# A change to a kernel

A Trainium2 kernel in raw Bass. Each change is traced through the code before it is run; then its result is given, and at the end why.

## The inputs

From the reference program:

~~~python
kernel_name = 'mk_seq_preln_d1_jaxref_r4_29c9e0'
_drawn_inputs = setup_inputs
def setup_inputs(seed: int=0):
    np.random.seed(seed)
    _w = jnp.asarray
    def _L0_attn_setup():
        import jax, jax.numpy as jnp
        import numpy as np
        NUM_HEADS = 16
        def _l2_normalize_complex(z):
            n = jnp.sqrt(jnp.sum(jnp.abs(z) ** 2, axis=-1, keepdims=True))
            return z / n
        key = jax.random.key(seed)
        k1, k2, k3, k4 = jax.random.split(key, 4)
        B, S, D = (4, 1024, 512)
        scale = 1.0 / np.sqrt(D)
        return {'x': jax.random.normal(k1, (B, S, D), dtype=jnp.float32), 'W_q': jax.random.normal(k2, (D, D), dtype=jnp.float32) * scale, 'W_kv': jax.random.normal(k3, (D, D), dtype=jnp.float32) * scale, 'W_o': jax.random.normal(k4, (D, D), dtype=jnp.float32) * scale}
    _L0_attn_in = _L0_attn_setup()
    def _L0_ffn_setup():
        import jax, jax.numpy as jnp
        import numpy as np
        B, S, H, I = (1, 64, 512, 1536)
        def _quantized_matmul(x, w, scale):
            wq = w.astype(jnp.float8_e4m3fn).astype(x.dtype)
            y = jnp.einsum('bsi,io->bso', x, wq)
            return y * scale
        key = jax.random.key(seed)
        ks = jax.random.split(key, 7)
        return {'x': jax.random.normal(ks[0], (B, S, H), dtype=jnp.float32), 'gate_w': jax.random.normal(ks[1], (H, I), dtype=jnp.float32) * 0.02, 'up_w': jax.random.normal(ks[2], (H, I), dtype=jnp.float32) * 0.02, 'down_w': jax.random.normal(ks[3], (I, H), dtype=jnp.float32) * 0.02, 'gate_scale': jax.random.uniform(ks[4], (I,), dtype=jnp.float32, minval=0.5, maxval=1.5), 'up_scale': jax.random.uniform(ks[5], (I,), dtype=jnp.float32, minval=0.5, maxval=1.5), 'down_scale': jax.random.uniform(ks[6], (H,), dtype=jnp.float32, minval=0.5, maxval=1.5)}
    _L0_ffn_in = _L0_ffn_setup()
    _d = {'L0_attn_x': _L0_attn_in['x'], 'L0_attn_W_q': _L0_attn_in['W_q'], 'L0_attn_W_kv': _L0_attn_in['W_kv'], 'L0_attn_W_o': _L0_attn_in['W_o'], 'L0_ffn_gate_w': _L0_ffn_in['gate_w'], 'L0_ffn_up_w': _L0_ffn_in['up_w'], 'L0_ffn_down_w': _L0_ffn_in['down_w'], 'L0_ffn_gate_scale': _L0_ffn_in['gate_scale'], 'L0_ffn_up_scale': _L0_ffn_in['up_scale'], 'L0_ffn_down_scale': _L0_ffn_in['down_scale']}
    _x0 = _d['L0_attn_x']
    _d['L0_attn_x'] = jax.random.normal(jax.random.fold_in(jax.random.key(seed), 1), (4, 512, 512), dtype=_x0.dtype)
    del _x0
    return _d
def setup_inputs(seed=0):
    import zlib
    import numpy as np
    out = dict(_drawn_inputs(seed))
    spreads = {}
    factors = {}
    for name, (base, spread) in spreads.items():
        noise = np.random.default_rng([zlib.crc32(name.encode()), seed]).standard_normal(out[name].shape)
        drawn = base * np.exp(spread * noise) if base else spread * noise
        out[name] = jnp.asarray(drawn.astype(out[name].dtype))
    for name, factor in factors.items():
        out[name] = (out[name] * factor).astype(out[name].dtype)
    return out
~~~

## The kernel

This version passes the check below. Parts that the changes do not touch are left out, as marked.

~~~python
import numpy as np
import concourse.bass as bass
from concourse import mybir
from contextlib import ExitStack
F32 = mybir.dt.float32
F32R = mybir.dt.float32r
F16 = mybir.dt.float16
BF16 = mybir.dt.bfloat16
U16 = mybir.dt.uint16
ALU = mybir.AluOpType
ACT = mybir.ActivationFunctionType
AX = mybir.AxisListType
P = 128
NB = 4
NT = 4
KT = 4
D = 512
NI = 12
# ... lines 19 to 21 left out
def constants():
# ... lines 23 to 35 left out
        inv[r, r] = np.concatenate([ire, iim], 1)
    ident = np.eye(P)
    tri = np.triu(np.ones((P, P)))
# ... lines 39 to 72 stand in the diff
    order += [("tri", 0, 0), ("tri", 0, 1)] + [("wo", j) for j in range(KT)]
    order += [("pT", 0, 0), ("tri", 0, 2), ("tri", 0, 3), ("pT", 0, 1), ("o", 0, 0), ("pT", 0, 2), ("o", 0, 1),
              ("pT", 0, 3), ("o", 0, 2), ("o", 0, 3), ("hT", 0, 0), ("hT", 0, 1), ("qk", 1, 0, 0), ("hT", 0, 2),
              ("hT", 0, 3), ("qk", 1, 0, 1)]
    first = len(order)
    for b in range(1, NB):
# ... lines 79 to 82 left out
        for t in range(NT):
            order += ([("o", b, t - 1)] if t else []) + [("pT", b, t)] + ([("tri", b, t + 1)] if t < NT - 1 else [])
        order += [("o", b, 3), ("hT", b, 0), ("hT", b, 1), ("hT", b, 2), ("hT", b, 3)]
    at, before, last = {}, {}, {}
    for n, piece in enumerate(order):
        at[piece] = n % 8 if n < first else n % 2
        before[piece] = last.get(at[piece])
        last[at[piece]] = piece
    leaves = {}
    for n, piece in enumerate(order[:first]):
        leaves[n % 8] = piece
    return at, before, leaves
def build(nc, x, xT, w_q, w_kv, woT, gate_w, up_w, down_w, gs_d, us_d, ds_d, cst_d, cst2_d, out):
    ctx = ExitStack()
    with ctx:
        def sb(name, shape, dt):
            return ctx.enter_context(nc.sbuf_tensor(name, shape, dt))
        def sem(name):
            return ctx.enter_context(nc.semaphore(name))
        cst = sb("cst", [P, 256], F32)
        gu = sb("gu", [P, 3, 8, 512], F16)
        dw = sb("dw", [P, NI, 512], F32R)
        wf = sb("wf", [P, 2, 2, KT, 512], F32R)
        wo = sb("wo", [P, 2, KT, 512], F32R)
        xTr = sb("xTr", [P, 2, 512], F32)
        xTs = sb("xTs", [P, 2, KT, 512], F32R)
        qk = sb("qk", [P, NT, 2, 512], F32)
        ks = sb("ks", [P, 2, NT, 512], F16)
        tu = sb("tu", [P, 2, 512], F32)
        pT = sb("pT", [P, 2, 512], F32R)
        h = sb("h", [P, 2, NT, 512], F32)
        hT = sb("hT", [P, 2, 2, KT, 512], F16)
        fu = sb("fu", [P, 2, 2, 512], F32R)
        sl = sb("sl", [P, 2, 512], F32)
        ff = sb("ff", [P, 2, 512], F32)
        ds = sb("ds", [P, 512], F32)
        gs = sb("gs", [P, NI], F32)
# ... lines 120 to 131 stand in the diff
        wst = sb("wst", [P, 8, 6], F32)
        wmv = sb("wmv", [P, 8, 2], F32)
# ... lines 134 to 137 left out
        stage = hT[:, 1, :, :, :].rearrange("p a k n -> p (a k n)").bitcast(F32).rearrange("p (s n) -> p s n", s=4)
        raw = [hT[:, 0, :, :, :].rearrange("p a k n -> p (a k n)").bitcast(F32).rearrange("p (s n) -> p s n", s=4),
               gu[:, 1, :, :].rearrange("p k n -> p (k n)").bitcast(F32).rearrange("p (s n) -> p s n", s=4)]
        woR = gu[:, 2, :, :].rearrange("p k n -> p (k n)").bitcast(F32).rearrange("p (s n) -> p s n", s=4)
        def bank(name):
            return ctx.enter_context(nc.psum_tensor(name, [P, 512], F32))
        bd = [bank(f"bd{i}") for i in range(NT)]
        bg, bu = bank("bg"), bank("bu")
        ba = [bank("ba0"), bank("ba1")] + [bg, bu] + bd
        s_fold, s_qk, s_tri, s_pT, s_o, s_hT = (sem("pe_" + n) for n in ("fold", "qk", "tri", "pT", "o", "hT"))
# ... lines 148 to 158 stand in the diff
        d_x1 = [sem(f"d_xT0_{k}") for k in range(KT)]
        d_xtr = [sem(f"d_xtr{k}") for k in range(2)]
        d_x = [[sem(f"d_x{s}{t}") for t in range(NT)] for s in range(2)]
        d_o = [[sem(f"d_o{s}{t}") for t in range(NT)] for s in range(2)]
# ... lines 163 to 187 stand in the diff
            return norms(b)[t // 2 if b == 0 else 0]
        def emptied(piece):
            kind, *at = piece
            if kind == "fold":
                return v_wf, 4 * at[0] + at[1] + 1
            if kind == "wo":
                return a_wolo, at[0] + 1
            if kind == "qk":
                return a_cp, 8 * at[0] + 2 * at[1] + at[2] + 1
            return {"tri": v_U, "pT": v_pT, "o": v_h, "hT": v_hT}[kind], 4 * at[0] + at[1] + 1
        def tail_value(i, t):
            order = [(0, 0), (1, 0), (0, 1), (2, 0), (1, 1), (3, 0), (2, 1), (3, 1)]
            return 4 * (NB * NI - 2) + order.index((t, i - NI + 2)) + 1
        def d_done(n, t):
            return 4 * n + t + 1 if n < NB * NI - 2 else tail_value(n % NI, t)
# ... lines 203 to 205 left out
        pTs = [pT[:, :, :], fu[:, 0, :, :], fu[:, 1, :, :]]
        def fu_at(n):
            return pT[:, :, :] if n == NB * NI - 1 else fu[:, n % 2, :, :]
# ... lines 209 to 219 left out
        def x_low_done(b, k):
            if b == 0:
                return (p_x, k + 1) if k < 2 else (v_x, k - 1)
            return p_x, 2 + 4 * (b - 1) + k + 1
        def vacant(e, piece):
            if BEFORE[piece] is not None:
                e.wait_ge(*emptied(BEFORE[piece]))
        def pe_fold(e, w):
            for f in range(KT):
# ... lines 229 to 232 left out
                for k in range(KT):
# ... lines 234 to 239 left out
                    if f == KT - 1:
                        m.then_inc(s_fold, 1)
        def pe_qk(e, b, t, w):
            i = AT["qk", b, t, w]
            vacant(e, ("qk", b, t, w))
            for k in range(KT):
                for part_x, part_w in ((0, 0), (0, 1), (1, 0)):
                    if part_x == part_w and t == 0:
                        e.wait_ge(*x_low_done(b, k))
# ... lines 249 to 253 left out
        def pe_tri(e, b, t):
# ... lines 255 to 258 left out
            if b == 0 and t == 0:
                e.wait_ge(a_tr, 1)
# ... lines 261 to 272 left out
        def pe_o(e, b, t):
            i = AT["o", b, t]
            src = pTs[pT_at(b, t)]
# ... lines 276 to 279 left out
            for j in range(KT):
                for part_p, part_w in ((0, 0), (0, 1), (1, 0)):
                    m = e.matmul(ba[i][:, :], src[:, part_p, P * j:P * j + P], wo[:, part_w, j, :],
# ... lines 283 to 291 left out
        def pe_wo_high(e, j):
# ... lines 293 to 297 left out
            e.matmul(ba[i][:, :], inv, woR[:, j, :], start=True, stop=True).then_inc(s_wohi, 1)
        def pe_wo_low(e, j):
            i = AT["wo", j]
            e.wait_ge(a_wohi, j + 1)
            e.matmul(ba[i][:, :], minus[:, :], wo[:, 0, j, :], start=False, stop=True,
                     skip_group_check=True).then_inc(s_wolo, 1)
        def pe_gate_up(e, b, i):
            c, col, n = i // 4, P * (i % 4), b * NI + i
# ... lines 306 to 313 stand in the diff
                elif w == 0:
                    e.wait_ge(a_silu, n)
                else:
                    e.wait_ge(v_f, n)
                for k in range(KT):
                    for part in range(2):
                        m = e.matmul(bk[:, :], gu[:, c, 4 * w + k, col:col + P], hT[:, b % 2, part, k, :],
                                     start=k == 0 and part == 0, stop=k == KT - 1 and part == 1)
                m.then_inc(s_u if w else s_g, 1)
        def pe_down_tile(e, b, i, t):
            n = b * NI + i
# ... lines 325 to 331 stand in the diff
                else:
                    e.wait_ge(v_y, 4 * (b - 1) + t + 1)
            for part in range(2):
                m = e.matmul(bd[t][:, :], fu_at(n)[:, part, P * t:P * t + P], dw[:, i, :],
                             start=i == 0 and part == 0, stop=i == NI - 1 and part == 1)
            m.then_inc(s_d, 1)
        def pe_down(e, n):
            for t in range(NT):
                pe_down_tile(e, *divmod(n, NI), t)
        def tensor_program(e):
            pe_fold(e, 0)
            pe_fold(e, 1)
            for t in range(NT):
# ... lines 345 to 368 left out
            for b in range(NB):
                for i in range(NI):
                    n = b * NI + i
# ... lines 372 to 402 left out
            for t, i in ((0, NI - 2), (1, NI - 2), (0, NI - 1), (2, NI - 2), (1, NI - 1), (3, NI - 2), (2, NI - 1),
                         (3, NI - 1)):
                if (t, i) == (0, NI - 1):
                    e.wait_ge(v_fu, NB * NI)
# ... lines 407 to 411 left out
        def act_x(e, b, k):
# ... lines 413 to 415 left out
            e.activation(xTs[:, 0, k, :], x_part(b, k), ACT.Copy).then_inc(a_x, 1)
        def act_wf(e, w, k):
            e.wait_ge(s_fold, 4 * w + k + 1)
# ... lines 419 to 434 left out
        def act_sqrt1(e, b, ts):
            g = slice(ts[0], ts[-1] + 1)
            piece = n1_of(b, ts[0])
            e.wait_ge(v_n1, 8 * piece + 3)
            e.activation(Q[:, g, :], E[:, g, :], ACT.Sqrt).then_inc(a_rt1, 1)
        def act_sqrt2(e, b, ts):
            g = slice(ts[0], ts[-1] + 1)
            piece = n1_of(b, ts[0])
            e.wait_ge(v_n2, 5 * piece + 1)
            e.activation(E2[:, 1, g], E2[:, 0, g], ACT.Sqrt).then_inc(a_rt2, 1)
        def act_ks(e, b, t):
# ... lines 446 to 451 left out
            elif b > 1:
                e.wait_ge(s_tri, 4 * (b - 1) + t + 1)
            e.activation(ks[:, 0, t, :], qk[:, t, 1, :], ACT.Copy).then_inc(a_ks, 1)
        def act_row(e, b, t):
            if t == NT - 1:
# ... lines 457 to 461 left out
        def act_pT(e, b, t):
            slot = pT_at(b, t)
# ... lines 464 to 466 left out
            elif t == 3:
                e.wait_ge(s_o, 1)
            e.activation(pTs[slot][:, 0, :], ba[AT["pT", b, t]][:, :], ACT.Copy).then_inc(a_pT, 1)
        def act_hT(e, b, t):
            src = ba[AT["hT", b, t]][:, :].rearrange("p (k n) -> p k n", k=KT)
            e.wait_ge(s_hT, 4 * b + t + 1)
            if t == 0:
# ... lines 474 to 481 stand in the diff
        def act_silu(e, n):
            i = n % NI
            e.wait_ge(s_g, n + 1)
            if n == 0:
                e.wait_ge(d_sc, 48)
                e.wait_ge(s_wohi, KT)
            if n > 1:
                e.wait_ge(v_f, n - 1)
            e.activation(sl[:, n % 2, :], bg[:, :], ACT.Silu, scale=gs[:, i:i + 1]).then_inc(a_silu, 1)
        def act_fu(e, n):
            e.wait_ge(v_f, n + 1)
            if n < 2:
                e.wait_ge(s_o, 2 + n)
            elif n == NB * NI - 1:
                e.wait_ge(s_o, 4 * NB)
# ... lines 497 to 502 stand in the diff
            for j in range(KT):
                act_center(e, j)
            for k in range(KT):
                act_x(e, 0, k)
# ... lines 507 to 525 stand in the diff
                if j == 1:
                    act_sqrt1(e, 0, [2, 3])
                e.wait_ge(s_wohi, j + 1)
# ... lines 529 to 539 stand in the diff
            act_pT(e, 0, 3)
            act_sqrt2(e, 0, [0, 1])
            act_x(e, 1, 2)
            act_x(e, 1, 3)
            act_sqrt2(e, 0, [2, 3])
            act_hT(e, 0, 0)
            act_hT(e, 0, 1)
            act_qk(e, 1, 0, 0)
# ... lines 548 to 553 stand in the diff
                    act_silu(e, n)
                    if nxt < NB:
# ... lines 556 to 575 left out
                    if nxt < NB:
# ... lines 577 to 579 left out
                        if i == 2:
                            act_sqrt1(e, nxt, range(NT))
                        if 5 <= i <= 7:
                            act_row(e, nxt, i - 4)
                        if i == 9:
# ... lines 585 to 590 stand in the diff
            e.wait_ge(d_raw[j // KT][j % KT], 16)
            e.bn_stats(wst[:, j, :], raw[j // KT][:, j % KT, :]).then_inc(v_wst, 1)
# ... lines 593 to 595 left out
        def dve_less_w(e, j):
            e.wait_ge(v_wmv, j + 1)
            if j < KT:
                e.tensor_scalar(wmv[:, j, 1:2], wmv[:, j, 0:1], -1.0, None, ALU.mult).then_inc(v_cen, 1)
            else:
                rows = raw[1][:, j % KT, :]
                e.tensor_scalar(rows, rows, wmv[:, j, 0:1], None, ALU.subtract).then_inc(v_cst, 1)
        def dve_x_low(e, k):
            e.wait_ge(a_x, k + 1)
            e.tensor_tensor(xTs[:, 1, k, :], x_part(0, k), xTs[:, 0, k, :].bitcast(F32), ALU.subtract).then_inc(v_x, 1)
        def dve_wf(e, w, k):
# ... lines 607 to 640 stand in the diff
            e.wait_ge(a_sq, n + 1)
            e.tensor_reduce(S[:, t, NH * w:NH * w + NH], v, AX.X, ALU.add).then_inc(v_sum, 1)
# ... lines 643 to 647 left out
        def dve_norm_head(e, b, ts):
            g, n = slice(ts[0], ts[-1] + 1), len(ts)
            at = 8 * n1_of(b, ts[0])
            e.wait_ge(v_mv1, 2 * (4 * b + ts[-1]) + 2)
            e.tensor_scalar(E[:, g, 0], mv1[:, g, 1], EPS, None, ALU.add).then_inc(v_n1, 1)
            e.wait_ge(v_n1, at + 1)
            e.reciprocal(rv[:, g], E[:, g, 0]).then_inc(v_n1, 1)
            e.wait_ge(v_n1, at + 2)
            e.wait_ge(v_sum, 8 * b + 2 * ts[-1] + 2)
            e.tensor_tensor(E[:, g, 1:33], S[:, g, :], rv[:, g].unsqueeze(2).broadcast_to([P, n, 32]),
                            ALU.mult).then_inc(v_n1, 1)
        def dve_refine(e, sem_, at, e_ap, q_ap, y_ap, a_ap, out_ap):
            e.reciprocal(y_ap, q_ap).then_inc(sem_, 1)
            e.wait_ge(sem_, at + 1)
            e.scalar_tensor_tensor(out=a_ap, in0=y_ap, scalar=-0.5, in1=y_ap, op0=ALU.mult, op1=ALU.mult).then_inc(sem_, 1)
            e.wait_ge(sem_, at + 2)
            e.tensor_tensor(a_ap, a_ap, e_ap, ALU.mult).then_inc(sem_, 1)
            e.wait_ge(sem_, at + 3)
            e.scalar_tensor_tensor(out=out_ap, in0=a_ap, scalar=1.5, in1=y_ap, op0=ALU.add, op1=ALU.mult).then_inc(sem_, 1)
        def dve_norm_tail(e, b, ts):
            g, n = slice(ts[0], ts[-1] + 1), len(ts)
# ... lines 669 to 677 stand in the diff
            e.wait_ge(v_n1, 8 * n1_of(b, t) + 8)
            e.wait_ge(a_cp, 8 * b + 2 * t + w + 1)
            e.tensor_tensor(split_heads(qk[:, t, w, :]), split_heads(qk[:, t, w, :]), head_scale(t, w),
                            ALU.mult).then_inc(v_kn if w else v_qn, 1)
        def dve_product(e, b, t):
# ... lines 683 to 689 left out
            if b > 0 and t < NT - 1:
# ... lines 691 to 695 left out
            e.tensor_tensor(T, qn, bank_[:, :], ALU.mult).then_inc(v_T, 1)
            (q_re, q_im), (c_re, c_im) = split_parts(qn), split_parts(bank_[:, :])
            u_re, u_im = split_parts(U)
            e.tensor_tensor(u_re, q_re, c_im, ALU.mult).then_inc(v_T, 1)
            e.tensor_tensor(u_im, q_im, c_re, ALU.mult).then_inc(v_U, 1)
        def dve_pT(e, b, t):
            dst = pTs[pT_at(b, t)]
            e.wait_ge(a_pT, 4 * b + t + 1)
            e.tensor_tensor(dst[:, 1, :], ba[AT["pT", b, t]][:, :], dst[:, 0, :].bitcast(F32), ALU.subtract).then_inc(v_pT, 1)
        def dve_o(e, b, t):
# ... lines 706 to 709 left out
            e.tensor_tensor(hh, ba[AT["o", b, t]][:, :], hh, ALU.add).then_inc(v_h, 1)
# ... lines 711 to 714 left out
        def dve_ln2(e, b, ts):
            g = slice(ts[0], ts[-1] + 1)
            piece = n1_of(b, ts[0])
            e.wait_ge(v_mv2, 2 * (4 * b + ts[-1]) + 2)
            e.tensor_scalar(E2[:, 0, g], mv2[:, g, 1], EPS, None, ALU.add).then_inc(v_n2, 1)
            e.wait_ge(a_rt2, piece + 1)
            dve_refine(e, v_n2, 5 * piece + 1, E2[:, 0, g], E2[:, 1, g], E2[:, 2, g], E2[:, 3, g], E2[:, 4, g])
        def dve_hn(e, b, t):
            e.wait_ge(v_n2, 5 * n1_of(b, t) + 5)
            e.wait_ge(p_ks, 4 * b + NT)
            e.tensor_scalar(qk[:, t, 1, :], h[:, b % 2, t, :], mv2[:, t, 0:1], E2[:, 4, t:t + 1], ALU.subtract,
                            ALU.mult).then_inc(v_hn, 1)
        def dve_hT(e, b, t):
            src = ba[AT["hT", b, t]][:, :].rearrange("p (k n) -> p k n", k=KT)
            e.wait_ge(a_hT, 4 * b + t + 1)
            e.tensor_tensor(hT[:, b % 2, 1, :, P * t:P * t + P], src, hT[:, b % 2, 0, :, P * t:P * t + P],
                            ALU.subtract).then_inc(v_hT, 1)
        def dve_f(e, n):
            b, i = divmod(n, NI)
# ... lines 734 to 737 left out
            elif i in (1, 2) and b > 0:
                e.wait_ge(p_out, 4 * (b - 1) + 2 + i)
            e.scalar_tensor_tensor(out=ff[:, n % 2, :], in0=bu[:, :], scalar=us[:, i:i + 1], in1=sl[:, n % 2, :],
                                   op0=ALU.mult, op1=ALU.mult).then_inc(v_f, 1)
        def dve_fu(e, n):
            e.wait_ge(a_fu, n + 1)
            e.tensor_tensor(fu_at(n)[:, 1, :], ff[:, n % 2, :], fu_at(n)[:, 0, :].bitcast(F32),
                            ALU.subtract).then_inc(v_fu, 1)
# ... lines 746 to 749 left out
        def dve_scale_out(e, b, t):
            e.wait_ge(s_d, d_done(NI * b + NI - 1, t))
            if b < NB - 1:
                if t > 1:
                    e.wait_ge(p_out, 4 * b + t - 1)
                else:
                    e.wait_ge(v_fu, NI * (b + 1) + t)
            else:
                e.wait_ge(v_fu, NI * NB)
            e.tensor_tensor(y_at(b, t), bd[t][:, :], ds[:, :], ALU.mult).then_inc(v_y, 1)
        def vector_program(e):
            e.memset(Q[:, 0, 0:1], 1.0).then_inc(v_one, 1)
# ... lines 762 to 770 left out
            dve_less_w(e, 2 * KT - 1)
            dve_x_low(e, 2)
# ... lines 773 to 872 stand in the diff
                            dve_hT(e, nxt, 0)
                            dve_hT(e, nxt, 1)
# ... lines 875 to 890 stand in the diff
                        if i == 3:
                            dve_scale(e, nxt, 1, 1)
# ... lines 893 to 895 left out
                        if i == 4:
                            for t in range(1, NT):
# ... lines 898 to 900 left out
                        if i == 9:
                            dve_ln2(e, nxt, range(NT))
                            for t in range(NT):
# ... lines 904 to 911 stand in the diff
            for t in range(NT):
                dve_scale_out(e, NB - 1, t)
            for t in (3, 2):
                hh = h[:, (NB - 1) % 2, t, :]
                e.wait_ge(v_y, 4 * (NB - 1) + t + 1)
                e.tensor_tensor(hh, y_at(NB - 1, t), hh, ALU.add).then_inc(v_out, 1)
# ... lines 918 to 927 stand in the diff
                e.wait_ge(d_carry, 16 * (3 * (b - 1) + t))
                e.tensor_tensor(qk[0:1, t, 1, :], qk[0:1, t, 1, :], qk[0:1, t - 1, 1, :], ALU.add).then_inc(p_carry, 1)
            e.wait_ge(a_ks, 4 * b + t + 1)
            e.tensor_tensor(ks[:, 1, t, :], qk[:, t, 1, :], ks[:, 0, t, :], ALU.subtract).then_inc(p_ks, 1)
        def pool_product(e, b, t):
            n = 4 * b + t
            buf = tu if T_OWN[n] else ff
            qn = qk[:, t, 0, :]
            q_re, q_im = split_parts(qn)
            (t_re, t_im), (u_re, u_im) = split_parts(buf[:, 0, :]), split_parts(buf[:, 1, :])
            e.wait_ge(v_U, n + 1)
            e.tensor_tensor(q_re, t_re, t_im, ALU.subtract).then_inc(p_re, 1)
            e.tensor_tensor(q_im, u_re, u_im, ALU.add).then_inc(p_im, 1)
            e.wait_ge(p_re, n + 1)
            e.wait_ge(p_im, n + 1)
            e.tensor_copy(slot_0(qn), slot_0(buf[:, 0, :])).then_inc(p_z, 1)
        def pool_out(e, b, t):
            hh = h[:, b % 2, t, :]
            e.wait_ge(v_y, 4 * b + t + 1)
            e.tensor_tensor(hh, y_at(b, t), hh, ALU.add).then_inc(p_out, 1)
# ... lines 948 to 1002 stand in the diff
                    if b + 2 < NB and 6 <= i < 10:
                        pool_x(e, b + 2, i - 6)
            pool_out(e, NB - 1, 0)
            pool_out(e, NB - 1, 1)
        def sp_xT(e, b, k):
            src = xT[P * k:P * k + P, D * b:D * b + D]
            if b == 0:
                e.dma_start(h[:, 1, k, :], src).then_inc(d_x1[k], 16)
                return
            if b > 1 or k > 1:
                was = (b, k - 2) if k > 1 else (b - 1, k + 2)
                e.wait_ge(a_x, 4 * was[0] + was[1] + 1)
                e.wait_ge(*x_low_done(*was))
            e.dma_start(xTr[:, k % 2, :], src).then_inc(d_xtr[k % 2], 16)
# ... lines 1017 to 1037 stand in the diff
            else:
                e.wait_ge(p_out, 4 * b + t + 1)
            e.dma_start(out[D * b + P * t:D * b + P * t + P, :], h[:, b % 2, t, :]).then_inc(d_o[b % 2][t], 16)
        def sync_program(e):
            for w, src in ((0, w_q), (1, w_kv)):
                for f in range(KT):
                    e.dma_start(raw[w][:, f, :], src[P * f:P * f + P, :]).then_inc(d_raw[w][f], 16)
                    if w == 0 and f == 0:
# ... lines 1046 to 1084 stand in the diff
                        if b + 1 < NB:
                            sp_x(e, b + 1)
# ... lines 1087 to 1094 left out
            for t in range(NT):
                e.wait_ge(d_o[0][t], 16 * 2)
                e.wait_ge(d_o[1][t], 16 * 2)
        with nc.Block() as block:
            @block.sync
            def _(e):
                sync_program(e)
            @block.tensor
            def _(e):
                tensor_program(e)
            @block.scalar
            def _(e):
                scalar_program(e)
            @block.vector
            def _(e):
                vector_program(e)
            @block.gpsimd
            def _(e):
                gpsimd_program(e)
def kernel(L0_attn_x, L0_attn_W_q, L0_attn_W_kv, L0_attn_W_o, L0_ffn_gate_w, L0_ffn_up_w, L0_ffn_down_w,
# ... lines 1115 to 1119 left out
    arrays = {
# ... lines 1121 to 1127 left out
        "down_w": np.ascontiguousarray(L0_ffn_down_w),
        "gs": np.ascontiguousarray(np.asarray(L0_ffn_gate_scale).reshape(NI, P).T),
        "us": np.ascontiguousarray(np.asarray(L0_ffn_up_scale).reshape(NI, P).T),
# ... lines 1131 to 1141 left out
~~~

## The check

Each version is built for the chip and then run in the instruction-level simulator with its race detector on. The run must end, and the outputs must be finite and agree with the reference within bounds. A version can fail by a data race, a semaphore race, a deadlock, NaN or inf, wrong values, a read of memory that it has not written, or a refusal by the build. The simulator fills memory that was never written with NaN and refuses most reads of bytes that still belong to an earlier tile. The race detector takes semaphore waits and drains, with what follows from them, as order. Queue order serves between TensorE's matmuls and transposes, except in the row-tile case below; on another engine it does not order a compute instruction's write after an earlier compute instruction's read, whatever the distance. It also counts as data races, when nothing orders them, two engines on one PSUM bank and 32-partition quadrant, reads included; two matmuls from different row tiles of one tiling mode into one bank and quadrant; and two Pool instructions in which different Q7 cores both read or both write the same 16 partitions, the cores being counted from each operand's start partition. A wait on an engine's compute instruction covers its earlier compute instructions. Most reads of SBUF or PSUM bytes last written under another tensor's name are refused, padding included.

## Change 1, to the kernel above

~~~diff
--- before.py
+++ after.py
@@ -39,34 +39,10 @@
     ones = np.ones((P, P))
     return (np.concatenate([fwd, ident], 1).astype(np.float32),
             np.concatenate([inv, tri, ones], 1).astype(np.float32))
-ROUNDING = {
-    "a1": "eepep", "a2": "eepp", "a3": "ee", "a4": "pp", "a5": "e",
-    "p1": "e", "p2": "d", "p8": "p", "p9": "p", "p11": "e", "p12": "epd", "gu0": "epe", "split0": "ep", "end0": "ed",
-    "gu1": "pe", "q10": "eep", "q11": "peed", "split1": "e", "stats": "ppp", "end1": "epe", "gu2": "p", "q30": "ep",
-    "kv0": "ee", "end3": "p", "gu4": "p", "split4": "eed", "end4": "e", "kv1": "p", "end5": "e", "gu6": "ed",
-    "kv2": "p", "end6": "de", "gu7": "de", "kv3": "e", "split7": "p", "end7": "ep", "split8": "ep", "gu9": "p",
-}
-PLACES = (["a0", "a1", "a2", "a3", "a4", "a5", "p0", "p1", "p2", "p3", "p4", "p5", "p6", "p7", "p8", "p9", "p10",
-           "p11", "p12", "gu0", "split0", "end0", "gu1", "q10", "q11", "split1", "stats", "end1",
-           "gu2", "q30", "split2", "end2", "gu3", "kv0", "split3", "end3"]
-          + [f"{what}{i}" for i in (4,) for what in ("gu", "split", "end")]
-          + [name for i in (5, 6, 7) for name in (f"gu{i}", f"kv{i - 4}", f"split{i}", f"end{i}")]
-          + [f"{what}{i}" for i in range(8, NI) for what in ("gu", "split", "end")])
-def rounding_table(n_chunks):
-    steps, expos, rounds, on = {}, 0, 0, {}
-    for place in PLACES:
-        steps[place] = []
-        for what in ROUNDING.get(place, ""):
-            if what == "e":
-                if expos < n_chunks:
-                    steps[place].append(("e", expos))
-                    expos += 1
-            elif rounds < n_chunks:
-                steps[place].append((what, rounds))
-                on[rounds] = (what, sum(w == what for w, _ in on.values()) + 1)
-                rounds += 1
-    assert expos == rounds == n_chunks
-    return steps, on
+NPR = 18
+NEAR = 8
+SIZES = {0: (8, 9), 1: (9, 11), 2: (11, 12), 3: (12, 13), 4: (13, 14), 5: (14, 15), 6: (15, 16), 7: (16, 17), 8: (17, 18)}
+ROUNDS = {0: (7, 9), 1: (9, 10), 3: (12, 13), 4: (13, 14), 5: (14, 15), 6: (15, 16), 7: (16, 17), 8: (17, 18)}
 def tenancies():
     order = [("fold", w, k) for w in range(2) for k in range(KT)]
     order += [("qk", 0, t, w) for t in range(NT) for w in range(2)]
@@ -120,12 +96,12 @@
         us = sb("us", [P, NI], F32)
         tr16 = sb("tr16", [P, 2, P], F16)
         minus = sb("minus", [P, P], F32R)
-        mq = sb("mq", [P, 3, 512], BF16)
+        mq = sb("mq", [P, 2, 2, 512], BF16)
         bst = sb("bst", [P, 8, 6], F32)
         mv1 = sb("mv1", [P, NT, 2], F32)
         mv2 = sb("mv2", [P, NT, 2], F32)
         S = sb("S", [P, NT, 32], F32)
-        E, Q, y0, ya, yy = (sb(n, [P, NT, 33], F32) for n in ("E", "Q", "y0", "ya", "yy"))
+        E, Q, y0 = (sb(n, [P, NT, 33], F32) for n in ("E", "Q", "y0"))
         rv = sb("rv", [P, NT], F32)
         sc = sb("sc", [P, NT, 32], F32)
         E2 = sb("E2", [P, 5, NT], F32)
@@ -148,11 +124,12 @@
         s_g, s_u, s_d, s_wohi, s_wolo = (sem("pe_" + n) for n in ("g", "u", "d", "wohi", "wolo"))
         a_cen, a_wf, a_x, a_sq, a_cp, a_ks, a_row = (sem("act_" + n) for n in ("cen", "wf", "x", "sq", "cp", "ks", "row"))
         a_pT, a_hT, a_silu, a_fu, a_wohi, a_wolo = (sem("act_" + n) for n in ("pT", "hT", "silu", "fu", "wohi", "wolo"))
-        a_rt1, a_rt2, a_tr, a_minus = (sem("act_" + n) for n in ("rt1", "rt2", "tr", "minus"))
+        a_rt1, a_rt2, a_tr, a_minus, a_size = (sem("act_" + n) for n in ("rt1", "rt2", "tr", "minus", "size"))
         v_one, v_cen, v_cst, v_wf, v_x = (sem("dve_" + n) for n in ("one", "cen", "cst", "wf", "x"))
         v_sum, v_mv1, v_n1, v_kn, v_qn, v_T, v_U = (sem("dve_" + n) for n in ("sum", "mv1", "n1", "kn", "qn", "T", "U"))
         v_pT, v_h, v_mv2, v_n2, v_hn, v_hT = (sem("dve_" + n) for n in ("pT", "h", "mv2", "n2", "hn", "hT"))
-        v_f, v_fu, v_y, v_out, v_ex, v_rd, v_add = (sem("dve_" + n) for n in ("f", "fu", "y", "out", "ex", "rd", "add"))
+        v_f, v_fu, v_y, v_out, v_unit, v_add, v_rd = (
+            sem("dve_" + n) for n in ("f", "fu", "y", "out", "unit", "add", "rd"))
         v_wst, v_wmv = sem("dve_wst"), sem("dve_wmv")
         p_x, p_carry, p_ks, p_re, p_im, p_z, p_out, p_rd, p_add = (
             sem("pool_" + n) for n in ("x", "carry", "ks", "re", "im", "z", "out", "rd", "add"))
@@ -163,25 +140,31 @@
         d_st = [sem(f"d_st{s}") for s in range(4)]
         d_raw = [[sem(f"d_raw{w}{f}") for f in range(KT)] for w in range(2)]
         d_cst, d_cst2, d_wo, d_sc, d_carry = (sem("d_" + n) for n in ("cst", "cst2", "wo", "sc", "carry"))
-        chunks = []
+        pairs = []
         for c in range(3):
             for w, src in ((0, gate_w), (1, up_w)):
-                for k in range(KT):
-                    chunks.append((src[P * k:P * k + P, 512 * c:512 * c + 512], gu[:, c, 4 * w + k, :], c, None))
-            for i in range(4 * c, 4 * c + 4):
-                chunks.append((down_w[P * i:P * i + P, :], dw[:, i, :], c, i))
-        NC_ = len(chunks)
-        steps, rounded_on = rounding_table(NC_)
+                for k in (0, 2):
+                    pairs.append((src[P * k:P * k + 2 * P, 512 * c:512 * c + 512],
+                                  gu[:, c, 4 * w + k:4 * w + k + 2, :]))
+            for i in (4 * c, 4 * c + 2):
+                pairs.append((down_w[P * i:P * i + 2 * P, :], dw[:, i:i + 2, :]))
+        assert len(pairs) == NPR
         AT, BEFORE, LEAVES = tenancies()
+        def stage_at(n):
+            slot = 2 * (n % 4 if n < NEAR else n % 2)
+            return stage[:, slot:slot + 2, :] if slot < 4 else h[:, 1, slot - 4:slot - 2, :]
+        def stage_before(n):
+            if n < NEAR:
+                return (n - 4 if n > 3 else None), n // 4 + 1
+            return (n - 4 if n < NEAR + 2 else n - 2), (NEAR // 4 + (n - NEAR) // 2 + 1)
+        def size_at(n):
+            return mq[:, n % 2, :, :] if n % 6 > 3 else pairs[n][1].bitcast(BF16)
         def rounded(n):
-            what, count = rounded_on[n]
-            return (p_rd if what == "p" else v_rd), count
-        def rounded_all(ns):
-            on = {}
-            for n in ns:
-                what, count = rounded_on[n]
-                on[what] = max(on.get(what, 0), count)
-            return [(p_rd if what == "p" else v_rd, count) for what, count in on.items()]
+            if n in (10, 11):
+                return v_rd, n - 9
+            return p_rd, (n + 1 if n < 10 else n - 1)
+        def stage_landed(n):
+            return d_st[n % 4 if n < NEAR else n % 2], 16 * stage_before(n)[1]
         def norms(b):
             return [0, 1] if b == 0 else [b + 1]
         def n1_of(b, t):
@@ -306,8 +289,7 @@
             if i == 0:
                 e.wait_ge(v_hT, 4 * b + NT)
             if b == 0 and i % 4 == 0:
-                for s, value in rounded_all(range(12 * c, 12 * c + 8)):
-                    e.wait_ge(s, value)
+                e.wait_ge(*rounded(6 * c + 3))
             for w, bk in ((0, bg), (1, bu)):
                 if n == 0:
                     e.wait_ge(*emptied(LEAVES[2 + w]))
@@ -325,7 +307,7 @@
             if t == 0:
                 e.wait_ge(v_fu, n + 1)
                 if b == 0:
-                    e.wait_ge(*rounded(12 * (i // 4) + 8 + i % 4))
+                    e.wait_ge(*rounded(6 * (i // 4) + 4 + i % 4 // 2))
             if i == 0:
                 if b == 0:
                     e.wait_ge(*emptied(LEAVES[4 + t]))
@@ -474,8 +456,8 @@
                 if b == 0:
                     e.wait_ge(s_fold, 4)
                 elif b == 1:
-                    for s, value in rounded_all(range(NC_)):
-                        e.wait_ge(s, value)
+                    e.wait_ge(*rounded(11))
+                    e.wait_ge(*rounded(NPR - 1))
                 else:
                     e.wait_ge(s_u, NI * (b - 1))
             e.activation(hT[:, b % 2, 0, :, P * t:P * t + P], src, ACT.Copy).then_inc(a_hT, 1)
@@ -497,6 +479,15 @@
             else:
                 e.wait_ge(s_d, 4 * (n - 1))
             e.activation(fu_at(n)[:, 0, :], ff[:, n % 2, :], ACT.Copy).then_inc(a_fu, 1)
+        def act_size(e, n):
+            e.wait_ge(*stage_landed(n))
+            if n == 6:
+                e.wait_ge(s_fold, 8)
+            if n == 12:
+                e.wait_ge(s_wohi, KT)
+            if n % 6 > 3 and n > 5:
+                e.wait_ge(*rounded(n - 6))
+            e.activation(size_at(n), stage_at(n), ACT.Abs, scale=2.0 ** 20).then_inc(a_size, 1)
         def scalar_program(e):
             e.wait_ge(v_one, 1)
             e.activation(Q[:, 0, 1:2], Q[:, 0, 0:1], ACT.Sqrt)
@@ -507,19 +498,23 @@
             for w in range(2):
                 for k in range(KT):
                     act_wf(e, w, k)
+                act_size(e, w)
             act_qk(e, 0, 0, 0)
             act_qk(e, 0, 0, 1)
+            act_size(e, 2)
             e.wait_ge(d_cst, 16)
             e.activation(minus[:, :], ident, ACT.Copy, scale=-1.0).then_inc(a_minus, 1)
             e.wait_ge(d_cst2, 16)
             e.activation(tr16[:, :, :], cst2[:, 128:384].rearrange("p (a n) -> p a n", a=2), ACT.Copy).then_inc(a_tr, 1)
             act_qk(e, 0, 1, 0)
             act_qk(e, 0, 1, 1)
+            act_size(e, 3)
             act_sqrt1(e, 0, [0, 1])
             act_qk(e, 0, 2, 0)
             act_qk(e, 0, 2, 1)
             act_ks(e, 0, 0)
             act_ks(e, 0, 1)
+            act_size(e, 4)
             act_qk(e, 0, 3, 0)
             act_qk(e, 0, 3, 1)
             for j in range(KT):
@@ -529,11 +524,13 @@
                 e.activation(wo[:, 0, j, :], ba[AT["wo", j]][:, :], ACT.Copy).then_inc(a_wohi, 1)
             act_ks(e, 0, 2)
             act_ks(e, 0, 3)
+            act_size(e, 5)
             act_pT(e, 0, 0)
             for j in range(KT):
                 e.wait_ge(s_wolo, j + 1)
                 e.activation(wo[:, 1, j, :], ba[AT["wo", j]][:, :], ACT.Copy).then_inc(a_wolo, 1)
             act_pT(e, 0, 1)
+            act_size(e, 6)
             act_pT(e, 0, 2)
             act_x(e, 1, 0)
             act_x(e, 1, 1)
@@ -548,6 +545,7 @@
             act_hT(e, 0, 2)
             act_hT(e, 0, 3)
             act_qk(e, 1, 0, 1)
+            act_size(e, 7)
             for b in range(NB):
                 for i in range(NI):
                     n, nxt = b * NI + i, b + 1
@@ -585,6 +583,9 @@
                             act_sqrt2(e, nxt, range(NT))
                         if i == 10:
                             act_hT(e, nxt, 2)
+                    if b == 0 and i in SIZES:
+                        for pair in range(*SIZES[i]):
+                            act_size(e, pair)
                     if b + 2 < NB and 6 <= i < 10:
                         act_x(e, b + 2, i - 6)
         def dve_stats_w(e, j):
@@ -607,34 +608,14 @@
             e.wait_ge(a_wf, 4 * w + k + 1)
             e.tensor_tensor(wf[:, w, 1, k, :], ba[AT["fold", w, k]][:, :], wf[:, w, 0, k, :].bitcast(F32),
                             ALU.subtract).then_inc(v_wf, 1)
-        def dve_expo(e, n):
-            m = mq[:, n % 3, :]
-            top = stage[:, n % 4, :].bitcast(U16).rearrange("p (n t) -> p n t", t=2)[:, :, 1]
-            e.wait_ge(d_st[n % 4], 16 * (n // 4 + 1))
-            if n >= 3:
-                e.wait_ge(*rounded(n - 3))
-            e.tensor_scalar(m.bitcast(U16), top, 0x7F80, 0x0040, ALU.bitwise_and, ALU.bitwise_or).then_inc(v_ex, 1)
-            e.wait_ge(v_ex, 2 * n + 1)
-            e.tensor_scalar(m, m, 1.5 * 2.0 ** -6, 2.0 ** 20, ALU.max, ALU.mult).then_inc(v_ex, 1)
-        def round_chunk(e, n):
-            what, count = rounded_on[n]
-            _, dst, c, i = chunks[n]
-            added, done = (p_add, p_rd) if what == "p" else (v_add, v_rd)
-            piece, m = stage[:, n % 4, :], mq[:, n % 3, :]
-            e.wait_ge(v_ex, 2 * n + 2)
-            e.tensor_tensor(piece, piece, m, ALU.add).then_inc(added, 1)
-            e.wait_ge(added, count)
-            if i is None and c == 2 and n % 12 == 0:
-                e.wait_ge(s_wohi, KT)
-            if i is None and c == 1 and n % 12 == 0:
-                e.wait_ge(s_fold, 8)
-            e.tensor_tensor(dst, piece, m, ALU.subtract).then_inc(done, 1)
-        def dve_spare(e, place):
-            for what, n in steps.get(place, ()):
-                if what == "e":
-                    dve_expo(e, n)
-                elif what == "d":
-                    round_chunk(e, n)
+        def dve_unit(e, n):
+            e.wait_ge(a_size, n + 1)
+            e.tensor_scalar(size_at(n), size_at(n), 1.5 * 2.0 ** 14, None, ALU.max).then_inc(v_unit, 1)
+        def dve_round(e, n):
+            e.wait_ge(v_unit, n + 1)
+            e.tensor_tensor(stage_at(n), stage_at(n), size_at(n), ALU.add).then_inc(v_add, 1)
+            e.wait_ge(v_add, rounded(n)[1])
+            e.tensor_tensor(pairs[n][1], stage_at(n), size_at(n), ALU.subtract).then_inc(v_rd, 1)
         def dve_sum(e, b, t, w):
             n = 8 * b + 2 * t + w
             v = tu[:, w, :].rearrange("p (c j) -> p c j", c=NH)
@@ -669,9 +650,9 @@
             piece = n1_of(b, ts[0])
             at = 8 * piece
             e.wait_ge(a_rt1, piece + 1)
-            dve_refine(e, v_n1, at + 3, E[:, g, :], Q[:, g, :], y0[:, g, :], ya[:, g, :], yy[:, g, :])
+            dve_refine(e, v_n1, at + 3, E[:, g, :], Q[:, g, :], y0[:, g, :], Q[:, g, :], E[:, g, :])
             e.wait_ge(v_n1, at + 7)
-            e.tensor_tensor(sc[:, g, :], yy[:, g, 1:33], yy[:, g, 0:1].broadcast_to([P, n, 32]), ALU.mult).then_inc(v_n1, 1)
+            e.tensor_tensor(sc[:, g, :], E[:, g, 1:33], E[:, g, 0:1].broadcast_to([P, n, 32]), ALU.mult).then_inc(v_n1, 1)
         def head_scale(t, w):
             return sc[:, t, NH * w:NH * w + NH].unsqueeze(2).broadcast_to([P, NH, HD])
         def dve_scale(e, b, t, w):
@@ -773,100 +754,79 @@
             dve_x_low(e, 3)
             for k in range(KT):
                 dve_wf(e, 0, k)
-            dve_spare(e, "a0")
+            dve_unit(e, 0)
             for k in range(KT):
                 dve_wf(e, 1, k)
-            dve_spare(e, "a1")
+            dve_unit(e, 1)
             dve_sum(e, 0, 0, 0)
             dve_sum(e, 0, 0, 1)
             for t in range(NT):
                 dve_stats1(e, 0, t)
-            dve_spare(e, "a2")
+            dve_unit(e, 2)
             dve_sum(e, 0, 1, 0)
             dve_sum(e, 0, 1, 1)
+            dve_unit(e, 3)
             dve_norm_head(e, 0, [0, 1])
-            dve_spare(e, "a3")
             dve_norm_tail(e, 0, [0, 1])
-            dve_spare(e, "a4")
             dve_scale(e, 0, 0, 1)
             dve_scale(e, 0, 1, 1)
             dve_sum(e, 0, 2, 0)
             dve_sum(e, 0, 2, 1)
             dve_scale(e, 0, 0, 0)
             dve_scale(e, 0, 1, 0)
-            dve_spare(e, "a5")
+            dve_unit(e, 4)
             dve_sum(e, 0, 3, 0)
             dve_product(e, 0, 0)
-            dve_spare(e, "p0")
             dve_sum(e, 0, 3, 1)
             dve_norm_head(e, 0, [2, 3])
             dve_norm_tail(e, 0, [2, 3])
             dve_scale(e, 0, 2, 1)
             dve_scale(e, 0, 3, 1)
             dve_product(e, 0, 1)
+            dve_unit(e, 5)
             dve_pT(e, 0, 0)
             dve_scale(e, 0, 2, 0)
             dve_scale(e, 0, 3, 0)
             dve_product(e, 0, 2)
-            dve_spare(e, "p1")
             dve_product(e, 0, 3)
             dve_pT(e, 0, 1)
-            dve_spare(e, "p2")
             dve_o(e, 0, 0)
             dve_pT(e, 0, 2)
-            dve_spare(e, "p3")
-            dve_spare(e, "p4")
+            dve_unit(e, 6)
             dve_o(e, 0, 1)
             dve_pT(e, 0, 3)
             dve_ln2(e, 0, [0, 1])
-            dve_spare(e, "p5")
             dve_hn(e, 0, 0)
             dve_hn(e, 0, 1)
-            dve_spare(e, "p6")
             dve_o(e, 0, 2)
             dve_o(e, 0, 3)
-            dve_spare(e, "p7")
             dve_ln2(e, 0, [2, 3])
             dve_hn(e, 0, 2)
             dve_hn(e, 0, 3)
-            dve_spare(e, "p8")
             dve_hT(e, 0, 0)
             dve_hT(e, 0, 1)
-            dve_spare(e, "p9")
             dve_hT(e, 0, 2)
             dve_hT(e, 0, 3)
-            dve_spare(e, "p10")
             dve_sum(e, 1, 0, 0)
-            dve_spare(e, "p11")
             dve_sum(e, 1, 0, 1)
-            dve_spare(e, "p12")
+            dve_unit(e, 7)
             for b in range(NB):
                 for i in range(NI):
                     n, nxt = b * NI + i, b + 1
                     dve_f(e, n)
-                    if b == 0:
-                        dve_spare(e, f"gu{i}")
-                        if 5 <= i <= 7:
-                            dve_spare(e, f"kv{i - 4}")
                     if nxt < NB:
                         if i in (0, 1) and (nxt, i) != (1, 0):
                             for w in range(2):
                                 dve_sum(e, nxt, i, w)
-                                if b == 0:
-                                    dve_spare(e, f"q{i}{w}")
                         if i == 2:
                             for w in range(2):
                                 dve_sum(e, nxt, 3, w)
-                                if b == 0:
-                                    dve_spare(e, f"q3{w}")
                         if 6 <= i <= 9:
                             dve_o(e, nxt, i - 6)
                         if 5 <= i <= 8:
                             dve_pT(e, nxt, i - 5)
                         if i == 3:
                             dve_scale(e, nxt, 0, 1)
-                            if b == 0:
-                                dve_spare(e, "kv0")
                         if i == 4:
                             dve_product(e, nxt, 0)
                         if i == 10:
@@ -875,16 +835,12 @@
                         if i == 11:
                             dve_hT(e, nxt, 3)
                     dve_fu(e, n)
-                    if b == 0:
-                        dve_spare(e, f"split{i}")
                     if nxt < NB:
                         if i == 1:
                             dve_sum(e, nxt, 2, 0)
                             dve_sum(e, nxt, 2, 1)
                             for t in range(NT):
                                 dve_stats1(e, nxt, t)
-                                if t == 1 and b == 0:
-                                    dve_spare(e, "stats")
                         if i == 2:
                             dve_norm_head(e, nxt, range(NT))
                             dve_norm_tail(e, nxt, range(NT))
@@ -904,8 +860,11 @@
                                 dve_hn(e, nxt, t)
                         if i == 10:
                             dve_hT(e, nxt, 2)
-                    if b == 0:
-                        dve_spare(e, f"end{i}")
+                    if b == 0 and i in SIZES:
+                        for pair in range(*SIZES[i]):
+                            dve_unit(e, pair)
+                        if i in (2, 3):
+                            dve_round(e, 8 + i)
                     if i == 0 and b > 0:
                         for t in range(NT):
                             dve_scale_out(e, b - 1, t)
@@ -918,10 +877,12 @@
         def pool_x(e, b, k):
             e.wait_ge(a_x, 4 * b + k + 1)
             e.tensor_tensor(xTs[:, 1, k, :], x_part(b, k), xTs[:, 0, k, :].bitcast(F32), ALU.subtract).then_inc(p_x, 1)
-        def pool_spare(e, place):
-            for what, n in steps.get(place, ()):
-                if what == "p":
-                    round_chunk(e, n)
+        def pool_round(e, first, end):
+            for n in range(first, end):
+                e.wait_ge(v_unit, n + 1)
+                e.tensor_tensor(stage_at(n), stage_at(n), size_at(n), ALU.add).then_inc(p_add, 1)
+                e.wait_ge(p_add, rounded(n)[1])
+                e.tensor_tensor(pairs[n][1], stage_at(n), size_at(n), ALU.subtract).then_inc(p_rd, 1)
         def pool_ks(e, b, t):
             if b > 0 and t > 0:
                 e.wait_ge(v_kn, 4 * b + t + 1)
@@ -948,55 +909,34 @@
         def gpsimd_program(e):
             pool_x(e, 0, 0)
             pool_x(e, 0, 1)
-            for place in ("a0", "a1", "a2", "a3", "a4"):
-                pool_spare(e, place)
+            pool_round(e, 0, 4)
             pool_ks(e, 0, 0)
             pool_ks(e, 0, 1)
-            pool_spare(e, "a5")
+            pool_round(e, 4, 5)
             pool_product(e, 0, 0)
-            pool_spare(e, "p0")
             pool_ks(e, 0, 2)
             pool_ks(e, 0, 3)
             pool_product(e, 0, 1)
+            pool_round(e, 5, 6)
             pool_product(e, 0, 2)
-            pool_spare(e, "p1")
             pool_product(e, 0, 3)
-            pool_spare(e, "p2")
-            pool_spare(e, "p3")
-            pool_x(e, 1, 0)
-            pool_x(e, 1, 1)
-            pool_spare(e, "p4")
-            pool_x(e, 1, 2)
-            pool_x(e, 1, 3)
-            for place in ("p5", "p6", "p7", "p8", "p9", "p10", "p11", "p12"):
-                pool_spare(e, place)
+            for k in range(KT):
+                pool_x(e, 1, k)
+            pool_round(e, 6, 7)
             for b in range(NB):
                 for i in range(NI):
                     nxt = b + 1
-                    if b == 0:
-                        pool_spare(e, f"gu{i}")
                     if nxt < NB:
                         if 5 <= i <= 7:
                             pool_ks(e, nxt, i - 4)
-                            if b == 0:
-                                pool_spare(e, f"kv{i - 4}")
-                        if b == 0:
-                            for place in {1: ("q10", "q11"), 2: ("q30",)}.get(i, ()):
-                                pool_spare(e, place)
                         if i == 3:
                             pool_ks(e, nxt, 0)
-                            if b == 0:
-                                pool_spare(e, "kv0")
                         if i == 4:
                             pool_product(e, nxt, 0)
-                    if b == 0:
-                        pool_spare(e, f"split{i}")
-                        if i == 1:
-                            pool_spare(e, "stats")
-                    if nxt < NB and 5 <= i <= 7:
-                        pool_product(e, nxt, i - 4)
-                    if b == 0:
-                        pool_spare(e, f"end{i}")
+                        if 5 <= i <= 7:
+                            pool_product(e, nxt, i - 4)
+                    if b == 0 and i in ROUNDS:
+                        pool_round(e, *ROUNDS[i])
                     if i == 0 and b > 0:
                         for t in range(NT):
                             pool_out(e, b - 1, t)
@@ -1017,21 +957,20 @@
         def sp_x(e, b):
             for t in range(NT):
                 if b == 1:
-                    e.wait_ge(a_x, t + 1)
-                    e.wait_ge(*x_low_done(0, t))
+                    e.wait_ge(*rounded(NEAR - 2 + t // 2))
                 elif b > 1:
                     e.wait_ge(d_o[b % 2][t], 16 * (b // 2))
                 e.dma_start(h[:, b % 2, t, :], x[D * b + P * t:D * b + P * t + P, :]).then_inc(d_x[b % 2][t], 16)
-        def sp_chunk(e, n):
-            if n >= NC_:
-                return
-            if n >= 4:
-                e.wait_ge(*rounded(n - 4))
-            e.dma_start(stage[:, n % 4, :], chunks[n][0]).then_inc(d_st[n % 4], 16)
-        def sp_spare(e, place):
-            for what, n in steps.get(place, ()):
-                if what != "e":
-                    sp_chunk(e, n + 4)
+        def sp_weights(e, first, end):
+            for n in range(first, end):
+                before, _ = stage_before(n)
+                if before is not None:
+                    e.wait_ge(*rounded(before))
+                elif n >= 2:
+                    for k in (2 * n - 4, 2 * n - 3):
+                        e.wait_ge(a_x, k + 1)
+                        e.wait_ge(*x_low_done(0, k))
+                e.dma_start(stage_at(n), pairs[n][0].rearrange("(k p) n -> p k n", p=P)).then_inc(stage_landed(n)[0], 16)
         def sp_out(e, b, t):
             if b == NB - 1 and t > 1:
                 e.wait_ge(v_out, 4 - t)
@@ -1046,39 +985,24 @@
                         e.dma_start(cst[:, :], cst_d).then_inc(d_cst, 16)
             for k in range(KT):
                 sp_xT(e, 0, k)
-            sp_chunk(e, 0)
-            sp_chunk(e, 1)
+            sp_weights(e, 0, 2)
             e.dma_start(cst2, cst2_d).then_inc(d_cst2, 16)
             sp_x(e, 0)
-            sp_chunk(e, 2)
-            sp_chunk(e, 3)
+            sp_weights(e, 2, 4)
             e.dma_start(woR, woT.rearrange("(f p) n -> p f n", p=P)).then_inc(d_wo, 16)
             sp_xT(e, 1, 0)
             sp_xT(e, 1, 1)
             e.dma_start(gs[:, :], gs_d).then_inc(d_sc, 16)
             e.dma_start(us[:, :], us_d).then_inc(d_sc, 16)
             e.dma_start(ds[:, :], ds_d.rearrange("(a n) -> a n", a=1).broadcast_to([P, D])).then_inc(d_sc, 16)
-            for place in ("a0", "a1", "a2", "a3", "a4", "a5", "p0"):
-                sp_spare(e, place)
-            sp_x(e, 1)
-            for place in ("p1", "p2", "p3", "p4"):
-                sp_spare(e, place)
+            sp_weights(e, 4, 8)
             sp_xT(e, 1, 2)
             sp_xT(e, 1, 3)
-            for place in ("p5", "p6", "p7", "p8", "p9", "p10", "p11", "p12"):
-                sp_spare(e, place)
+            sp_weights(e, 8, 10)
+            sp_x(e, 1)
+            sp_weights(e, 10, NPR)
             for b in range(NB):
                 for i in range(NI):
-                    if b == 0:
-                        sp_spare(e, f"gu{i}")
-                        if 5 <= i <= 7:
-                            sp_spare(e, f"kv{i - 4}")
-                        for place in {1: ("q10", "q11"), 2: ("q30",), 3: ("kv0",)}.get(i, ()):
-                            sp_spare(e, place)
-                        sp_spare(e, f"split{i}")
-                        if i == 1:
-                            sp_spare(e, "stats")
-                        sp_spare(e, f"end{i}")
                     if i == 0 and b > 0:
                         for t in range(NT):
                             sp_out(e, b - 1, t)
~~~

### Trace

1. Hunks in order.
- The rounding table goes; NPR=18, NEAR=8, SIZES and ROUNDS come in.
- `mq` becomes [P,2,2,512] BF16; `ya` and `yy` go.
- Semaphores: `v_ex` out; `a_size` and `v_unit` in.
- `pairs`, `stage_at`, `stage_before`, `size_at` and `stage_landed` are new, and `rounded` has a new body.
- PE gate/up and down waits, and the `act_hT` wait for b=1, use the new `rounded`.
- `act_size`, `dve_unit`, `dve_round` and `pool_round` replace `dve_expo` and `round_chunk`.
- `dve_refine` writes into Q and E.
- The ACT, DVE, Pool and SP programs are rescheduled. SP loads pairs, four of them (2, 3, 6, 7) through h[:,1].

2. Space and shapes. `mq` grows from 3072 to 4096 B; `ya` and `yy` free 2·4·33·4 = 1056 B. Net −32 B. One more semaphore, about a hundred in all, is under the 256 on the core, of which some are reserved. A pair is 256×512, rearranged to [128,2,512]. It matches `stage[:, slot:slot+2, :]`, `h[:, 1, slot-4:slot-2, :]`, gu[P,2,512] and dw[P,2,512]. Partitions stay in dim 0.

3. Is the arithmetic still e4m3 rounding? `ACT.Abs, scale=2.0 ** 20` to bf16 gives M ≈ |x|·2^20, which `max` holds at 1.5·2^14 or above. For |x| in [2^e, 2^(e+1)), ulp(M) = 2^(e-3), three mantissa bits. M has 8 significant bits, so it is an even multiple of its ulp and ties go as before. Edge: x = −1.002·2^e with M = 2^(e+20). The sum drops a binade with ulp 2^(e-4), yet x is within 2^-8 relative of 2^e and still rounds to 2^e. Top edge: 1.998·2^e with M rounded up to 2^(e+21) rounds to 2^(e+1), as it should. The floor has ulp 2^-9, the subnormal step. The subtract is exact and fits fp16. Values are right.

4. Operands. The size of a gu pair sits in its destination as bf16, and the final subtract overwrites it as fp16: same address, same width, element for element, same tensor name. `tensor_scalar` max with an immediate is ordinary DVE work. Pool touches SBUF only. The Trainium skill's ScalarE page lists abs as filler in every table set, with fp32 or bf16 operands.

5. Counters. Pool rounds 0..9, then 12..17. `rounded(9)` = p_rd 10, `rounded(12)` = p_rd 11, `rounded(17)` = p_rd 16. DVE rounds 10 and 11: v_rd 1, 2. `p_add` and `v_add` use the same numbers. ACT and DVE take sizes 0..7 before the loop, then 8; 9,10; 11; …; 17 at i=8. Each increasing count matches its issue order.

6. Stage slots. d_st[0] serves n = 0, 4, 8, 10, 12, 14, 16 with thresholds 16, 32, 48, 64, 80, 96, 112. n=10: 2+1+1 = 4, so 64. n=16: 2+4+1 = 7, so 112. Each load waits for the former pair: 8 on 4, 9 on 5, 10 on 8, 17 on 15. Could two DMAs share a count in flight? `rounded(before)` follows v_unit, then a_size, then the landed wait, so the former DMA is complete. The DMA page's warning about two DMAs in flight on one semaphore does not bite.

7. h[:,1] held xT for b=0. Pair 2 waits for a_x and low parts of k=0,1; pair 3 for k=2,3. Pair 6 waits for 2, pair 7 for 3. `sp_x(e, 1)` waits `rounded(NEAR - 2 + t // 2)`: p_rd 7 for rows 0,1 and 8 for rows 2,3. Every earlier reader is covered, Pool's last subtract included.

8. Destinations. gu[:,1] is raw[1]: `act_size(6)` waits s_fold 8, and 7..9 follow on ACT. gu[:,2] is woR: n=12 waits `s_wohi, KT`. `mq`: pair 10 waits p_rd 5, pair 11 p_rd 6, pairs 16 and 17 v_rd 1 and 2. Does early writing of gu[:,0] hit `cst2`, a view whose defining line is left out? `act_silu` at n=0 waits `s_wohi, KT` before writing `sl`, which points to `sl` as the home of those constants; the change does not write `sl`.

9. `dve_refine` in place. The reciprocal reads Q, then y·y·(−0.5) overwrites Q after at+1; the multiply reads E after at+2; the last op overwrites E after at+3. ACT's read of E ended before `a_rt1`. `sc` waits at+7. The next head writes E after `dve_scale` waited for 8·piece+8. The next `act_sqrt1` writes Q after 8·piece+3 of the new piece, which covers every earlier DVE read. Closed.

10. Consumers. Gate/up waits: c=0 p_rd 4, c=1 p_rd 10, c=2 p_rd 14. Down: i=4 gives pair 10, i=6 pair 11, i=8 pair 16, i=10 pair 17. `act_hT(1,0)` overwrites stage after v_rd 2 and p_rd 16. All pairs are covered.

11. Deadlock before the loop. `act_size(4)` needs p_rd 1, from pool_x and unit 0, both early. `act_size(6)` needs p_rd 3. SP's xT(1,2) needs a_x 5 and p_x 3; `act_x(1,0)` follows size 6 and pT(0,2), and pool_x(1,0) precedes round 6. No ring.

12. In the loop. i=0: Pool 7, 8, so SP loads x(1) and pair 10. i=1: ACT sizes 9, 10; Pool 9 frees load 11. i=2: DVE round 10 frees load 12. i=3: ACT size 12, DVE unit 12, then round 11, which frees 13. i=5: size 14 needs Pool 12 from i=3. i=8: size 17 needs Pool 15 from i=6.

13. SP now blocks on pair 17 until p_rd 14, so xT(2,0) comes late. In ACT's i=6, `act_size(15)` stands before `act_x(2,0)`, and Pool rounds 15 before its pool_x(2,0). Would a carry DMA sit behind SP's block, with `pool_ks(1,1)` waiting on `d_carry`? The issuing line is left out. In the old order SP's "kv1" load waited for a rounding that Pool did after `pool_ks(1,1)`; a carry issued by SP after the i=5 spares would have hung that passing version. ACT is the likelier issuer, though this remains an inference.

14. Weighing: no printed line gives a race or a ring. The riskiest new access is the weight load into h[:,1], closed by the a_x/x_low waits and `rounded(NEAR - 2 + t // 2)`. The remaining doubt is a hang through unseen SP lines. The forecast is a pass.

Verdict before the run: it passes the check (chance of passing: 83 in 100).

### Result

The version passed the check. It also gave the right result on a Trainium2 chip.

## Why change 1 passed

A near version deadlocked:

~~~text
DeadlockException: Deadlock detected!
simulate(): machine quiescent with 43 timeline(s) still parked — deadlock:
  core 0 I-107: parked on SemWait { wait: SyncWait { sync_type: semaphore, id: 163, ant_name: Some("pool_rd"), wait_mode: sem_ge_imm, wait_value: Some(7), wait_reg: None }, receive_overhead_ns: 0 }
  core 0 I-2678: parked on SemWait { wait: SyncWait { sync_type: semaphore, id: 144, ant_name: Some("dve_n2"), wait_mode: sem_ge_imm, wait_value: Some(1), wait_reg: None }, receive_overhead_ns: 8 }
[cut]
~~~

From that version to this one:

~~~diff
--- before.py
+++ after.py
@@ -531,4 +531,5 @@
                 e.activation(wo[:, 1, j, :], ba[AT["wo", j]][:, :], ACT.Copy).then_inc(a_wolo, 1)
             act_pT(e, 0, 1)
+            act_size(e, 6)
             act_pT(e, 0, 2)
             act_x(e, 1, 0)
@@ -536,5 +537,4 @@
             act_pT(e, 0, 3)
             act_sqrt2(e, 0, [0, 1])
-            act_size(e, 6)
             act_x(e, 1, 2)
             act_x(e, 1, 3)
@@ -791,7 +791,7 @@
             dve_product(e, 0, 3)
             dve_pT(e, 0, 1)
-            dve_unit(e, 6)
             dve_o(e, 0, 0)
             dve_pT(e, 0, 2)
+            dve_unit(e, 6)
             dve_o(e, 0, 1)
             dve_pT(e, 0, 3)
~~~

The order most easily broken is that of pair 6 against the second layer norm's square root. `dve_unit(e, 6)` waits for `a_size` 7, which `act_size(e, 6)` gives. `act_sqrt2(e, 0, [0, 1])` waits for `v_n2` 1, which `dve_ln2(e, 0, [0, 1])` gives.

In the near version ACT had `act_size(e, 6)` after that `act_sqrt2`, and DVE had `dve_unit(e, 6)` before that `dve_ln2`. Each engine waited for what the other would issue later. The message fits: I-2678 is parked on `dve_n2` at 1, which is this `act_sqrt2`. I-107, on `pool_rd` at 7, is likely the first wait of `sp_x(e, 1)`, `rounded(NEAR - 2 + t // 2)`. Pool's round 6 could not pass `v_unit` 7. The other parked timelines are cut.

Here `act_size(e, 6)` follows `act_pT(e, 0, 1)`. It needs only the landed pair, whose load waited for `p_rd` 3, and `s_fold` 8. DVE takes unit 6 after `dve_pT(e, 0, 2)`, still ahead of `dve_ln2`, so ACT alone breaks the ring. The rule comes from the code and the message: a wait must not stand before work on its own in-order queue that its signal depends on. The run on the chip agrees.

The trace in hindsight. The forecast was right. Step 11 decided it only in part: it gives `act_size(6)` its `p_rd` 3 and ends "No ring", but never sets `act_size(e, 6)` and `dve_unit(e, 6)` against `act_sqrt2` and `dve_ln2`, the pair that hung the near version. Step 5 compared the order of counts only. Recounted: −32 B, thresholds 64 and 112, `p_rd` 14 for the load of pair 17. Steps 8 and 13 rested on left-out lines, the home of `cst2` and the issuer of the carry DMA. The pass settles that the latter does not hang and that the checker finds no fault over `cst2`.

To carry over. When a producer and consumer step are slotted into two in-order engine programs that already signal each other, check for each pair that no wait already on the producer's queue ahead of it depends on work placed behind the consumer's wait.
